# A change to a kernel

A Trainium2 kernel in raw Bass. Each change is traced through the code before it is run; then its result is given, and at the end why.

## The inputs

From the reference program:

~~~python
kernel_name = 'mk_seq_postln_d2_jaxref_r8_638d07'
~~~

The reference program's inputs, by name, type and shape:

~~~text
L0_attn_x: float32 [4, 1024, 128]
L0_attn_Wq: float32 [128, 1024]
L0_attn_bq: float32 [1024]
L0_attn_Wk: float32 [128, 1024]
L0_attn_bk: float32 [1024]
L0_attn_Wv: float32 [128, 1024]
L0_attn_bv: float32 [1024]
L0_attn_Wo: float32 [1024, 128]
L0_ffn_w1_w: float32 [512, 128]
L0_ffn_w1_s: float32 [512]
L0_ffn_w2_w: float32 [512, 128]
L0_ffn_w2_s: float32 [512]
L0_ffn_h1_w: float32 [512, 512]
L0_ffn_h1_s: float32 [512]
L0_ffn_h2_w: float32 [512, 512]
L0_ffn_h2_s: float32 [512]
L0_ffn_w3_w: float32 [128, 512]
L0_ffn_w3_s: float32 [128]
L1_attn_in_proj_w: float32 [512, 128]
L1_attn_conv_w: float32 [256, 1, 4]
L1_attn_conv_b: float32 [256]
L1_attn_x_proj_w: float32 [40, 256]
L1_attn_dt_proj_w: float32 [256, 8]
L1_attn_dt_proj_b: float32 [256]
L1_attn_A_log: float32 [256, 16]
L1_attn_D_param: float32 [256]
L1_attn_out_proj_w: float32 [128, 256]
L1_ffn_W1: float32 [512, 128]
L1_ffn_b1: float32 [512]
L1_ffn_W2: float32 [128, 512]
L1_ffn_b2: float32 [128]
~~~

## The kernel

This version passes the check below. Parts that the changes do not touch are left out, as marked.

~~~python
from contextlib import ExitStack
import concourse.bass as bass
from concourse import mybir
ALU = mybir.AluOpType
ACT = mybir.ActivationFunctionType
AX = mybir.AxisListType
F32 = mybir.dt.float32
F32R = mybir.dt.float32r
BF16 = mybir.dt.bfloat16
P = 128
BANK = 512
BATCH, CTX, D = 4, 1024, 128
TOK = BATCH * CTX
HEADS, DK = 16, 64
PAIRS = HEADS // 2
CHUNKS = TOK // BANK
TILES = BANK // P
HID = 512
EPS = 1e-5
WQ, WK, WV = 0, 256, 512
WBQ, WBK, WBV = 640, 642, 644
WCOLS = 772
def attention(nc, xT, wpk, ident, mask, ot_d):
    ITERS = BATCH * PAIRS
    NT = CTX // P
# ... lines 26 to 37 left out
    def copied(who, s, upto=None):
        n = sum(e == who for u in range(s) for _, _, _, e in pieces(u))
        return n + sum(e == who for _, _, _, e in pieces(s)[:upto or 0])
    ACOP, DCOP = copied("act", STEPS), copied("dve", STEPS)
    def last_copy(s, bank):
        for u in range(s - 1, -1, -1):
            for k, (b, _, _, e) in enumerate(pieces(u)):
# ... lines 45 to 50 left out
    with ExitStack() as ctx:
        def sb(name, shape, dt):
            return ctx.enter_context(nc.sbuf_tensor(name, shape, dt))
        def sem(name):
            return ctx.enter_context(nc.semaphore(name))
# ... lines 56 to 72 left out
        idf = sb("a_idf", [P, P], F32)
# ... lines 74 to 76 left out
        ps = ctx.enter_context(nc.psum_tensor("a_ps", [P, 2, 1024], F32))
# ... lines 78 to 109 left out
        def _(sp):
            sp.dma_start(idf[:, :], ident).then_inc(const_in, 16)
# ... lines 112 to 133 left out
        def _(pool):
            def split_weights(i):
                pool.wait_ge(w_in, 16 * (i + 1))
                pool.sem_inc(held, 1)
# ... lines 138 to 142 left out
                pool.sem_inc(held, 1)
                pool.tensor_scalar(wh[:, :], w[:, 0:512], 1.0, 1.0, ALU.mult, ALU.mult).then_inc(w_scaled, 1)
                pool.wait_ge(w_scaled, 3 * i + 3)
                pool.tensor_tensor(wl[:, :], w[:, 0:512], wh[:, :].bitcast(F32),
                                   ALU.subtract).then_inc(w_split, 1)
            def normalise(it, j):
                pool.wait_ge(rinv_done, STEPS * it + j + 1)
                pool.sem_inc(held, 1)
# ... lines 151 to 154 left out
            def body(it, last):
                for s in range(STEPS):
                    if not last or s + LAG - 1 < STEPS:
                        normalise(it, s + LAG - 1)
                    if s == 4 and not last:
                        pool.wait_ge(pj_done, UNITS + PJ * it)
                        split_weights(it + 1)
# ... lines 162 to 164 left out
            with pool.Fori(0, ITERS - 1) as it:
                body(it, False)
            body(ITERS - 1, True)
        @block.scalar
        def _(act):
# ... lines 170 to 172 left out
            def project_hi(g, m, n):
# ... lines 174 to 176 left out
                dst = (qs if query else kh)[:, h, cols]
                bias = w[:, (WBQ if query else WBK) + h:(WBQ if query else WBK) + h + 1]
                act.activation(dst, pj[:, :], ACT.Identity, bias=bias).then_inc(pj_hi, 1)
# ... lines 180 to 187 left out
            def copy_pieces(it, s):
                h, t = s // NT, s % NT
                dst = pt0 if t < 4 else pt1
                for bank, j0, n, who in pieces(s):
                    if who == "act":
                        act.wait_ge(t_done, STEPS * it + s + 1)
                        act.activation(dst[:, h, j0:j0 + n, (t % 4) * P:(t % 4 + 1) * P], pt[:, bank, 0:n, :],
                                       ACT.Copy).then_inc(t_act, 1)
            def copy_output(it, c):
                act.wait_ge(pv_done, 2 * it + c + 1)
                act.wait_ge(o_out[c], 16 * it)
                act.activation(ots[:, c, :], po[:, :], ACT.Copy).then_inc(o_copied, 1)
            def body(it, last):
                for s in range(STEPS):
                    copy_pieces(it, s)
                    if not last or s + LAG < STEPS:
                        exps(it, s + LAG)
                    if not last:
                        for n in SLOT_UNIT.get(s, []):
                            project_hi(UNITS + PJ * it + n, UNITS * (it + 1) + n - 2, n)
                    if s == PV0_SLOT:
                        copy_output(it, 0)
                copy_output(it, 1)
# ... lines 211 to 214 left out
            with act.Fori(0, ITERS - 1) as it:
                body(it, False)
            body(ITERS - 1, True)
        @block.tensor
        def _(pe):
            def project(g, n, b):
                h, query, half = unit(n)
                cols = slice((WQ if query else WK) + P * h, (WQ if query else WK) + P * (h + 1))
                pe.wait_ge(pj_free, g)
                at = b * CTX + half * BANK
                moving = [x[:, bass.ds(at, BANK)] for x in (xh, xl)]
                pe.matmul(pj[:, :], wh[:, cols], moving[0], start=True, stop=False)
                pe.matmul(pj[:, :], wh[:, cols], moving[1], start=False, stop=False)
                pe.matmul(pj[:, :], wl[:, cols], moving[0], start=False, stop=True).then_inc(pj_done, 1)
# ... lines 229 to 236 left out
            def scores(it, j):
# ... lines 238 to 241 left out
                for lo in range(0, width(t), BANK):
                    hi = min(lo + BANK, width(t))
                    dst = ps[:, j % 2, lo:hi]
                    diag = t >= 4 and hi == width(t)
                    pe.matmul(dst, q, kh[:, h, lo:hi], start=True, stop=False)
                    m = pe.matmul(dst, q, kl[:, h, lo:hi], start=False, stop=not diag)
# ... lines 248 to 251 left out
            def transposes(it, s):
                pe.wait_ge(norm_done, STEPS * it + s + 1)
                t = s % NT
                for bank, j0, n, who in pieces(s):
# ... lines 256 to 262 left out
                    for k in range(n):
                        j = j0 + k
                        m = pe.transpose(pt[:, bank, k, :], p[:, s % 4, j * P:(j + 1) * P], idf[:, :])
                m.then_inc(t_done, 1)
            def outputs(it, c):
                last = NT + 4 * c + 3
                pe.wait_ge(t_act, ACOP * it + copied("act", last + 1))
                pe.wait_ge(t_dve, DCOP * it + copied("dve", last + 1))
# ... lines 271 to 273 left out
                src = pt1 if c else pt0
                blocks = 4 * c + 4
                for j in range(blocks):
                    lo = max(0, (j - 4) * P)
                    for h in range(2):
                        m = pe.matmul(po[h * DK:(h + 1) * DK, lo:BANK], v[:, j, h * DK:(h + 1) * DK],
                                      src[:, h, j, lo:BANK], start=(j == 0), stop=(j == blocks - 1))
                m.then_inc(pv_done, 1)
            def body(it, last):
                for s in range(STEPS):
                    if not last or s + LAG < STEPS:
                        scores(it, s + LAG)
                    transposes(it, s)
                    for half in SLOT_V.get(s, []):
                        values(it, half)
                    if not last:
                        for n in SLOT_UNIT.get(s, []):
                            if n == 2:
                                pe.wait_ge(w_split, it + 2)
                            project(UNITS + PJ * it + n, n, (it + 1) // PAIRS)
                    if s == PV0_SLOT:
                        outputs(it, 0)
                outputs(it, 1)
            pe.wait_ge(x_lo, BATCH)
            pe.wait_ge(w_split, 1)
            for n in range(2, PJ):
                project(n - 2, n, 0)
# ... lines 301 to 304 left out
            with pe.Fori(0, ITERS - 1) as it:
                body(it, False)
            body(ITERS - 1, True)
        @block.vector
        def _(dve):
            dve.wait_ge(const_in, 32)
            dve.tensor_copy(idb[:, :], idf[:, :]).then_inc(const_ok, 1)
            dve.tensor_copy(mkb[:, :], mkf[:, :]).then_inc(const_ok, 1)
            for b in range(BATCH):
                dve.wait_ge(x_hi, b + 1)
                cols = slice(b * CTX, (b + 1) * CTX)
                dve.tensor_tensor(xl[:, cols], xb[:, b % 2, :], xh[:, cols].bitcast(F32),
                                  ALU.subtract).then_inc(x_lo, 1)
            def project_lo(m, n):
# ... lines 319 to 322 left out
                dst = (qs if query else kl)[rows, h, cols]
                hi = (qs if query else kh)[rows, h, cols].bitcast(F32)
                at = (WBQ if query else WBK) + h
                dve.scalar_tensor_tensor(dst, pj[rows, :], w[rows, at:at + 1], hi, ALU.add,
                                         ALU.subtract).then_inc(pj_free, 1)
# ... lines 328 to 342 left out
            def copy_pieces(it, s):
                h, t = s // NT, s % NT
                dst = pt0 if t < 4 else pt1
                for bank, j0, n, who in pieces(s):
                    if who == "dve":
                        dve.wait_ge(t_done, STEPS * it + s + 1)
                        dve.tensor_copy(dst[:, h, j0:j0 + n, (t % 4) * P:(t % 4 + 1) * P],
                                        pt[:, bank, 0:n, :]).then_inc(t_dve, 1)
            def body(it, last):
                for s in range(STEPS):
                    if not last or s + LAG < STEPS:
                        maxima(it, s + LAG)
                    if not last or s + LAG - 1 < STEPS:
                        inverse(it, s + LAG - 1)
                    copy_pieces(it, s)
                    for half in SLOT_V.get(s, []):
                        values(it, half)
                    if not last:
                        for n in SLOT_UNIT.get(s, []):
                            project_lo(UNITS * (it + 1) + n - 2, n)
            for n in range(2, PJ):
                project_lo(n - 2, n)
            for j in range(LAG):
                maxima(0, j)
                if j < LAG - 1:
                    inverse(0, j)
            with dve.Fori(0, ITERS - 1) as it:
                body(it, False)
            body(ITERS - 1, True)
def gated_ffn(nc, ot_d, x_tok, wo, w_in, w_hid, w_out, scales, s3, ident, y_d):
    KC = HID // P
# ... lines 374 to 379 stand in the diff
        def sem(name):
            return ctx.enter_context(nc.semaphore(name))
# ... lines 382 to 388 stand in the diff
        hl = sb("f_hl", [P, 2, KC, HID], F32R)
        w3h = sb("f_w3h", [P, KC, P], F32R)
        w3l = sb("f_w3l", [P, KC, P], F32R)
        sc = sb("f_sc", [P, 4, KC], F32)
        s3b = sb("f_s3b", [P, P], F32)
        idf = sb("f_idf", [P, P], F32)
        half = sb("f_half", [P, TILES], F32)
        r1 = sb("f_r1", [P, TILES, P], F32)
        r2 = sb("f_r2", [P, TILES, P], F32)
# ... lines 398 to 403 left out
        ah = sb("f_ah", [P, 3, KC, BANK], F32R)
        al = sb("f_al", [P, 3, KC, BANK], F32R)
        y2 = sb("f_y2", [P, TILES, P], F32)
        st = sb("f_st", [P, TILES, 6], F32)
        mv = sb("f_mv", [P, TILES, 2], F32)
        ve = sb("f_ve", [P, TILES], F32)
        rstd = sb("f_rstd", [P, TILES], F32)
        pu = ctx.enter_context(nc.psum_tensor("f_pu", [P, 4, BANK], F32))
        py = ctx.enter_context(nc.psum_tensor("f_py", [P, TILES, P], F32))
        pz = ctx.enter_context(nc.psum_tensor("f_pz", [P, TILES, P], F32))
        held = sem("f_held")
        c_in = sem("f_c_in")
        raw_in = sem("f_raw_in")
        raw_hi = sem("f_raw_hi")
        raw_lo = sem("f_raw_lo")
        half_ok = sem("f_half_ok")
        ot_in = sem("f_ot_in")
        xt_in = sem("f_xt_in")
        wo_done = sem("f_wo_done")
        chain = sem("f_chain")
        pow_done = sem("f_pow_done")
        tr_done = sem("f_tr_done")
        tr_hi = sem("f_tr_hi")
        tr_lo = sem("f_tr_lo")
        u_done = sem("f_u_done")
        gate_ok = sem("f_gate_ok")
        prod_ok = sem("f_prod_ok")
        gelu_ok = sem("f_gelu_ok")
        hi_ok = sem("f_hi_ok")
        lo_ok = sem("f_lo_ok")
        z_done = sem("f_z_done")
        x1_ok = sem("f_x1_ok")
        y_out = sem("f_y_out")
        WEIGHTS = [(w12h[:, 0, :], w12l[:, 0, :], HID), (w12h[:, 1, :], w12l[:, 1, :], HID),
# ... lines 438 to 458 stand in the diff
            sp.dma_start(xt[:, :, :], x_tok[1]).then_inc(xt_in, 16)
            with sp.Fori(0, CHUNKS - 2) as i:
                sp.wait_ge(wo_done, i + 2)
                sp.dma_start(ot[:, :, :], ot_d[i + 2]).then_inc(ot_in, 16)
                sp.wait_ge(chain, LINKS * i + LN1 + 1)
                sp.dma_start(xt[:, :, :], x_tok[i + 2]).then_inc(xt_in, 16)
                sp.wait_ge(chain, LINKS * i + LN1 + LINKS)
                sp.dma_start(y_d[i], y2[:, :, :]).then_inc(y_out, 16)
# ... lines 467 to 473 stand in the diff
                pool.wait_ge(chain, at)
                pool.tensor_tensor(rstd[:, :], ve[:, :], half[:, :], ALU.pow).then_inc(pow_done, 1)
            def split(i, k):
                layer = k // KC
                if layer == 0:
                    pool.wait_ge(prod_ok, KC * i + k + 1)
                else:
                    pool.wait_ge(gelu_ok, 2 * KC * i + k - KC + 1)
# ... lines 482 to 527 stand in the diff
        @block.tensor
        def _(pe):
            def project(n):
                pe.wait_ge(ot_in, 16 * (n + 1))
                if not isinstance(n, int):
                    pe.wait_ge(tr_lo, n)
                for t in range(TILES):
                    for r in range(PAIRS):
                        m = pe.matmul(py[:, t, :], ot[:, r, t * P:(t + 1) * P], wo_s[:, r, :],
                                      start=(r == 0), stop=(r == PAIRS - 1))
                m.then_inc(wo_done, 1)
            def transposes(n, at):
                pe.wait_ge(chain, at)
                for t in range(TILES):
                    m = pe.transpose(py[:, t, :], x1n[:, t, :], idf[:, :])
                m.then_inc(tr_done, 1)
            def unit(i, u, wh, wl, xh, xl):
                dst = pu[:, u % 4, :]
                n = len(wh)
                for k in range(n):
                    pe.matmul(dst, wh[k], xh[k], start=(k == 0), stop=False)
# ... lines 549 to 555 stand in the diff
                    if u >= 4:
                        if second:
# ... lines 558 to 573 stand in the diff
                        pe.wait_ge(lo_ok, 3 * KC * i + 2 * KC)
                    cols = slice(m * P, (m + 1) * P)
                    unit(i, KC + k, [hh[:, layer - 1, j, cols] for j in range(KC)],
# ... lines 577 to 585 stand in the diff
                        pe.matmul(pz[:, t, :], ah[:, 2, j, cols], w3h[:, j, :], start=(j == 0), stop=False)
                        pe.matmul(pz[:, t, :], al[:, 2, j, cols], w3h[:, j, :], start=False, stop=False)
                        m = pe.matmul(pz[:, t, :], ah[:, 2, j, cols], w3l[:, j, :], start=False, stop=(j == KC - 1))
                m.then_inc(z_done, 1)
# ... lines 590 to 604 stand in the diff
                    m = dve.bn_stats(st[:, t, :], r[:, t, :])
                m.then_inc(chain, 1)
                dve.wait_ge(chain, at + 1)
                dve.sem_inc(held, 1)
                for t in range(TILES):
                    m = dve.bn_aggr(mv[:, t, :], st[:, t, :])
                m.then_inc(chain, 1)
                dve.wait_ge(chain, at + 2)
                dve.tensor_scalar(ve[:, :], mv[:, :, 1], EPS, None, ALU.add).then_inc(chain, 1)
                dve.wait_ge(pow_done, n + 1)
                for t in range(TILES):
                    m = dve.tensor_scalar(dst[:, t, :], r[:, t, :], mv[:, t, 0:1], rstd[:, t:t + 1],
                                          ALU.subtract, ALU.mult)
                m.then_inc(chain, 1)
            def norm1(i, n, at):
                dve.wait_ge(wo_done, i + 1)
                dve.wait_ge(xt_in, 16 * (i + 1))
                dve.tensor_tensor(r1[:, :, :], py[:, :, :], xt[:, :, :], ALU.add).then_inc(chain, 1)
                norm(r1, x1n, n, at + 1)
            def tokens_lo(n):
                dve.wait_ge(tr_hi, n + 1)
                dve.tensor_tensor(x1l[:, :], py[:, :, :].rearrange("p t d -> p (t d)"), x1h[:, :].bitcast(F32),
                                  ALU.subtract).then_inc(tr_lo, 1)
            def split(i, k):
# ... lines 629 to 661 stand in the diff
def state_space(nc, y_d, w_proj, conv, w_x, w_dt, a_log, w_out, sel, ident, z_d):
    NB = 2
    NS = 16
    STEPS = NB * NS
    NT = CTX // P
    HALVES = CTX // BANK
    KW = 4
    CB, CD, CT = KW, KW + 1, KW + 2
    PE_PRE = 16
    ACT_PRE = 26
    DVE_PRE = 22
    LINKS = 9
    with ExitStack() as ctx:
        def sb(name, shape, dt):
            return ctx.enter_context(nc.sbuf_tensor(name, shape, dt))
        def sem(name):
            return ctx.enter_context(nc.semaphore(name))
# ... lines 679 to 681 left out
        raw = sb("m_raw", [P, 2 * NS * P], F32)
# ... lines 683 to 689 left out
        wo_s = sb("m_wo", [P, NB, P], F32)
        sl = sb("m_sl", [P, 2 * NS, P], F32R)
        idf = sb("m_idf", [P, P], F32)
# ... lines 693 to 713 left out
        ps = ctx.enter_context(nc.psum_tensor("m_ps", [P, 8 * BANK], F32))
        pb, pc, px, py = (ps[:, k * CTX:(k + 1) * CTX] for k in range(4))
# ... lines 716 to 718 left out
        c_in = sem("m_c_in")
        raw_in = sem("m_raw_in")
        raw_hi = sem("m_raw_hi")
        raw_lo = sem("m_raw_lo")
# ... lines 723 to 737 left out
        chain = sem("m_chain")
# ... lines 739 to 743 left out
        def _(sp):
# ... lines 745 to 747 left out
            def store(b):
                sp.wait_ge(chain, LINKS * (b + 1))
# ... lines 750 to 752 left out
            for k, (src, n) in enumerate(((w_proj, 4 * P), (w_dt, NB * P), (sel, 2 * NS * P))):
                if k:
                    sp.wait_ge(raw_lo, k)
                sp.dma_start(raw[:, 0:n], src).then_inc(raw_in, 16)
                if k == 0:
                    sp.dma_start(cv[:, :, :], conv).then_inc(c_in, 16)
                    sp.dma_start(wx[:, :, :], w_x).then_inc(c_in, 16)
                    sp.dma_start(av[:, :], a_log).then_inc(c_in, 16)
                    sp.dma_start(wo_s[:, :, :], w_out).then_inc(c_in, 16)
                    sp.dma_start(idf[:, :], ident).then_inc(c_in, 16)
            with sp.Fori(0, BATCH - 1) as b:
                sp.wait_ge(chain, LINKS * b + 5)
# ... lines 765 to 769 left out
        def _(pool):
            pool.memset(mhalf[:, :], -0.5).then_inc(mh_ok, 1)
            pool.wait_ge(mh_ok, 1)
            with pool.Fori(0, BATCH) as b:
# ... lines 774 to 780 left out
                pool.wait_ge(chain, LINKS * b + 8)
                pool.tensor_tensor(rstd[:, :], ve[:, :], mhalf[:, :], ALU.pow).then_inc(pow_done, 1)
        @block.scalar
        def _(act):
            for k, (dst, n) in enumerate(((wph[:, :], 4 * P), (wdh[:, :], NB * P),
                                          (sl[:, :, :].rearrange("p a b -> p (a b)"), 2 * NS * P))):
                act.wait_ge(raw_in, 16 * (k + 1))
                act.activation(dst, raw[:, 0:n], ACT.Copy).then_inc(raw_hi, 1)
            act.wait_ge(c_in, 80)
            act.activation(av[:, :], av[:, :], ACT.Exp).then_inc(a_exp, 1)
            with act.Fori(0, BATCH) as b:
                P0, A0, D0, S0 = PE_PRE * b, ACT_PRE * b, DVE_PRE * b, STEPS * b
                for half in range(HALVES):
                    cols = slice(half * BANK, (half + 1) * BANK)
                    act.wait_ge(pe_pre, P0 + half + 1)
                    act.activation(xh[:, cols], bank(half), ACT.Copy).then_inc(act_pre, 1)
                for u in range(4):
                    act.wait_ge(pe_pre, P0 + 3 + u)
                    at = KW - 1 + (u % 2) * BANK
                    act.activation(xin[:, u // 2, at:at + BANK], bank(2 + u), ACT.Copy).then_inc(act_pre, 1)
                for u in range(4):
                    act.wait_ge(pe_pre, P0 + 7 + u)
                    at = (u % 2) * BANK
                    act.activation(sz[:, u // 2, at:at + BANK], bank(6 + u), ACT.Silu).then_inc(act_pre, 1)
# ... lines 805 to 807 left out
                for half in range(HALVES):
                    cols = slice(half * BANK, (half + 1) * BANK)
                    act.wait_ge(pe_pre, P0 + 11 + half)
                    act.activation(xs[0:DK, cols], bank(2 + half)[0:DK, :], ACT.Copy).then_inc(act_pre, 1)
# ... lines 812 to 821 left out
                for k in range(STEPS):
# ... lines 823 to 833 left out
                    act.activation(cs[:, k % 2, :], pc, ACT.Copy).then_inc(c_copied, 1)
        @block.tensor
        def _(pe):
            pe.wait_ge(c_in, 80)
            pe.wait_ge(raw_lo, 2)
            pe.wait_ge(raw_hi, 3)
            with pe.Fori(0, BATCH) as b:
                P0, A0, D0, S0 = PE_PRE * b, ACT_PRE * b, DVE_PRE * b, STEPS * b
                pe.wait_ge(xt_in, 16 * HALVES * (b + 1))
                pe.wait_ge(chain, LINKS * b)
                for t in range(NT):
                    m = pe.transpose(ps[:, t * P:(t + 1) * P], xt[:, t, :], idf[:, :])
                    if t % TILES == TILES - 1:
                        m.then_inc(pe_pre, 1)
                for u in range(8):
                    cols = slice((u // 2) * P, (u // 2 + 1) * P)
                    at = slice((u % 2) * BANK, (u % 2 + 1) * BANK)
# ... lines 851 to 853 left out
                    pe.matmul(bank(2 + u), wph[:, cols], xh[:, at], start=True, stop=False)
                    pe.matmul(bank(2 + u), wph[:, cols], xl[:, at], start=False, stop=False)
                    pe.matmul(bank(2 + u), wpl[:, cols], xh[:, at], start=False, stop=True).then_inc(pe_pre, 1)
# ... lines 857 to 882 left out
                def add_up(k):
                    c, n = k // NS, k % NS
                    pe.wait_ge(hc_done, S0 + k + 1)
                    if k == NS:
                        pe.wait_ge(chain, LINKS * b + 1)
                    if k == 0:
                        pe.wait_ge(act_pre, A0 + 22)
                    for half in range(HALVES):
                        cols = slice(half * BANK, (half + 1) * BANK)
                        m = pe.matmul(py[:, cols], idf[:, :], hc[:, k % 2, cols], start=(n == 0), stop=(n == NS - 1))
# ... lines 893 to 900 left out
                pe.wait_ge(chain, LINKS * b + 4)
                for t in range(NT):
                    cols = slice(t * P, (t + 1) * P)
                    for c in range(NB):
                        m = pe.matmul(pb[:, cols], yz[:, c, cols], wo_s[:, c, :], start=(c == 0), stop=(c == NB - 1))
                m.then_inc(o_done, 1)
        @block.vector
        def _(dve):
            for k, (lo, hi, n) in enumerate(((wpl[:, :], wph[:, :], 4 * P), (wdl[:, :], wdh[:, :], NB * P))):
                dve.wait_ge(raw_hi, k + 1)
                dve.tensor_tensor(lo, raw[:, 0:n], hi.bitcast(F32), ALU.subtract).then_inc(raw_lo, 1)
# ... lines 912 to 915 left out
            with dve.Fori(0, BATCH) as b:
                P0, A0, D0, S0, L0 = PE_PRE * b, ACT_PRE * b, DVE_PRE * b, STEPS * b, LINKS * b
                for half in range(HALVES):
                    cols = slice(half * BANK, (half + 1) * BANK)
                    dve.wait_ge(act_pre, A0 + half + 1)
                    dve.tensor_tensor(xl[:, cols], bank(half), xh[:, cols].bitcast(F32), ALU.subtract).then_inc(dve_pre, 1)
# ... lines 922 to 929 left out
                for half in range(HALVES):
                    cols = slice(half * BANK, (half + 1) * BANK)
                    dve.wait_ge(act_pre, A0 + 13 + half)
                    dve.tensor_tensor(xs[DK:P, cols], bank(2 + half)[0:DK, :], xs[0:DK, cols].bitcast(F32),
                                      ALU.subtract).then_inc(dve_pre, 1)
                for c in range(NB):
                    at = D0 + 12 + 5 * c
                    dve.wait_ge(act_pre, A0 + 24 + 2 * c)
                    dve.tensor_scalar(dtx[:, c, :], ex[:, c, :], 1.0, None, ALU.add).then_inc(dve_pre, 1)
                    dve.wait_ge(dve_pre, at + 1)
                    dve.scalar_tensor_tensor(dtx[:, c, :], dtx[:, c, :], -1.0, ex[:, c, :], ALU.add,
                                             ALU.subtract).then_inc(dve_pre, 1)
                    dve.wait_ge(dve_pre, at + 2)
                    dve.tensor_tensor(dt[:, c, :], dt[:, c, :], dtx[:, c, :], ALU.subtract).then_inc(dve_pre, 1)
                    dve.wait_ge(dve_pre, at + 3)
                    dve.tensor_tensor(dt[:, c, :], dt[:, c, :], rl[:, c, :], ALU.add).then_inc(dve_pre, 1)
                    dve.wait_ge(dve_pre, at + 4)
                    dve.tensor_tensor(dtx[:, c, :], dt[:, c, :], xc[:, c, :], ALU.mult).then_inc(dve_pre, 1)
                dve.wait_ge(dve_pre, D0 + DVE_PRE)
                def gated(c):
                    dve.wait_ge(y_acc, S0 + NS * (c + 1))
                    dve.scalar_tensor_tensor(yz[:, c, :], xc[:, c, :], cv[:, c, CD:CD + 1], py, ALU.mult,
                                             ALU.add).then_inc(chain, 1)
                    dve.wait_ge(chain, L0 + 2 * c + 1)
                    dve.tensor_tensor(yz[:, c, :], yz[:, c, :], sz[:, c, :], ALU.mult).then_inc(chain, 1)
                for k in range(STEPS):
# ... lines 956 to 959 left out
                    if k == NS + 1:
                        gated(0)
# ... lines 962 to 967 left out
                gated(1)
# ... lines 969 to 975 left out
                dve.sem_inc(held, 1)
# ... lines 977 to 983 left out
                for t in range(NT):
                    m = dve.tensor_scalar(y3[:, t, :], r[:, t, :], mv[:, t, 0:1], rstd[:, t:t + 1], ALU.subtract, ALU.mult)
                m.then_inc(chain, 1)
def ternary_ffn(nc, z_d, w1, w2, b1, b2, ident, out):
    KC = HID // P
    ROUNDS = CHUNKS // 2
    LINKS = 7
    with ExitStack() as ctx:
        def sb(name, shape, dt):
            return ctx.enter_context(nc.sbuf_tensor(name, shape, dt))
        def sem(name):
            return ctx.enter_context(nc.semaphore(name))
        wr = sb("t_wr", [P, 2, HID], F32)
        above = sb("t_above", [P, 2, HID], F32)
        below = sb("t_below", [P, 2, HID], F32)
        wq = sb("t_wq", [P, 2, HID], F32R)
# ... lines 1000 to 1002 left out
        idf = sb("t_idf", [P, P], F32)
# ... lines 1004 to 1019 left out
        pu = ctx.enter_context(nc.psum_tensor("t_pu", [P, KC, BANK], F32))
# ... lines 1021 to 1023 left out
        c_in = sem("t_c_in")
# ... lines 1025 to 1035 left out
        lo_ok = sem("t_lo_ok")
        z_done = sem("t_z_done")
        chain = sem("t_chain")
        pow_done = sem("t_pow_done")
        y_out = [sem(f"t_y_out{i}") for i in range(2)]
        block = ctx.enter_context(nc.Block())
        def rounds(engine, body):
            with engine.Fori(0, ROUNDS - 1) as g:
                body(g, False)
            body(ROUNDS - 1, True)
        @block.sync
        def _(sp):
            for dst, src in ((wr[:, 0, :], w1), (wr[:, 1, :], w2), (idf[:, :], ident), (bv1[:, :], b1), (bv2[:, :], b2)):
                sp.dma_start(dst, src).then_inc(c_in, 16)
            for s in range(2):
                sp.dma_start(xt[:, s], z_d[s]).then_inc(xt_in[s], 16)
                sp.sem_inc(y_out[s], 16)
            def body(g, last):
                for s in range(2):
                    if not last:
                        sp.wait_ge(xb_ok, 2 * g + s + 1)
                        sp.dma_start(xt[:, s], z_d[2 * g + 2 + s]).then_inc(xt_in[s], 16)
                for s in range(2):
                    sp.wait_ge(chain, LINKS * (g + 1) + 6 + s)
                    sp.dma_start(out[2 * g + s], y[:, s]).then_inc(y_out[s], 16)
            rounds(sp, body)
            for s in range(2):
                sp.wait_ge(y_out[s], 16 * (ROUNDS + 1))
        @block.gpsimd
        def _(pool):
            def residual(g, s, first):
                pool.wait_ge(xt_in[s], 16 * (g + 1))
                pool.wait_ge(tr_done, 2 * g + s + 1)
                if not first:
                    pool.wait_ge(chain, LINKS * g + s + 1)
                pool.tensor_tensor(xb[:, s], xt[:, s], bv2[:, :].unsqueeze(1).to_broadcast([P, TILES, P]),
                                   ALU.add).then_inc(xb_ok, 1)
            def body(g, last):
                for s in range(2):
                    for k in range(KC):
                        pool.wait_ge(relu_ok, KC * (2 * g + s) + k + 1 + KC)
                        pool.sem_inc(held, 1)
                        pool.tensor_scalar(hh[:, s, k, :], hf[:, s, k, :], 1.0, 1.0, ALU.mult, ALU.mult).then_inc(hi_ok, 1)
                for s in range(2):
                    if not last:
                        residual(g + 1, s, False)
                pool.wait_ge(chain, LINKS * (g + 1) + 5)
                pool.tensor_tensor(rstd[:, :], ve[:, :], mhalf[:, :], ALU.pow).then_inc(pow_done, 1)
# ... lines 1084 to 1086 left out
            pool.wait_ge(c_in, 80)
            for s in range(2):
                residual(0, s, True)
            rounds(pool, body)
        @block.scalar
        def _(act):
            def tokens_hi(i, s):
                act.wait_ge(tr_done, i + 1)
                act.activation(xh[:, s, :], pt[:, s].rearrange("p t d -> p (t d)"), ACT.Copy).then_inc(tr_hi, 1)
            def body(g, last):
                for s in range(2):
                    for k in range(KC):
                        act.wait_ge(u_done, KC * (2 * g + s) + k + 1)
                        act.activation(hf[:, s, k, :], pu[:, k, :], ACT.Relu, bias=bv1[:, k:k + 1]).then_inc(relu_ok, 1)
                for s in range(2):
                    if not last:
                        tokens_hi(2 * g + 2 + s, s)
            act.sem_inc(relu_ok, KC)
            act.wait_ge(c_in, 80)
            for s in range(2):
                tokens_hi(s, s)
            rounds(act, body)
        @block.tensor
        def _(pe):
            def transposes(g, s):
                pe.wait_ge(xt_in[s], 16 * (g + 1))
                for t in range(TILES):
                    m = pe.transpose(pt[:, s, t, :], xt[:, s, t, :], idf[:, :])
                m.then_inc(tr_done, 1)
            def body(g, last):
                for s in range(2):
                    i = 2 * g + s
                    pe.wait_ge(tr_lo, i + 1)
                    for k in range(KC):
                        pe.wait_ge(relu_ok, KC * i + k + 1)
                        cols = slice(k * P, (k + 1) * P)
                        pe.matmul(pu[:, k, :], wq[:, 0, cols], xh[:, s, :], start=True, stop=False)
                        pe.matmul(pu[:, k, :], wq[:, 0, cols], xl[:, s, :], start=False, stop=True).then_inc(u_done, 1)
                for s in range(2):
                    if not last:
                        transposes(g + 1, s)
                for s in range(2):
                    pe.wait_ge(lo_ok, KC * (2 * g + s + 1))
                    pe.wait_ge(chain, LINKS * g + s + 1)
                    for t in range(TILES):
                        cols = slice(t * P, (t + 1) * P)
                        for k in range(KC):
                            pe.matmul(pz[:, s, t, :], hh[:, s, k, cols], wq[:, 1, k * P:(k + 1) * P], start=(k == 0), stop=False)
                            m = pe.matmul(pz[:, s, t, :], hl[:, s, k, cols], wq[:, 1, k * P:(k + 1) * P], start=False, stop=(k == KC - 1))
                    m.then_inc(z_done, 1)
            pe.wait_ge(c_in, 80)
# ... lines 1138 to 1143 left out
            rounds(pe, body)
        @block.vector
        def _(dve):
            def tokens_lo(i, s):
                dve.wait_ge(tr_hi, i + 1)
                dve.tensor_tensor(xl[:, s, :], pt[:, s].rearrange("p t d -> p (t d)"), xh[:, s, :].bitcast(F32),
                                  ALU.subtract).then_inc(tr_lo, 1)
            def body(g, last):
                for s in range(2):
                    for k in range(KC):
                        dve.wait_ge(hi_ok, KC * (2 * g + s) + k + 1)
                        dve.tensor_tensor(hl[:, s, k, :], hf[:, s, k, :], hh[:, s, k, :].bitcast(F32),
                                          ALU.subtract).then_inc(lo_ok, 1)
                for s in range(2):
                    if not last:
                        tokens_lo(2 * g + 2 + s, s)
                at = LINKS * (g + 1)
                for s in range(2):
                    dve.wait_ge(z_done, 2 * g + s + 1)
                    dve.wait_ge(xb_ok, 2 * g + s + 1)
                    dve.tensor_tensor(r[:, s], pz[:, s], xb[:, s], ALU.add).then_inc(chain, 1)
                for s in range(2):
                    dve.wait_ge(chain, at + 1 + s)
                    for t in range(TILES):
                        m = dve.bn_stats(st[:, TILES * s + t, :], r[:, s, t, :])
                m.then_inc(chain, 1)
                dve.wait_ge(chain, at + 3)
                dve.sem_inc(held, 1)
                for t in range(2 * TILES):
                    m = dve.bn_aggr(mv[:, t, :], st[:, t, :])
                m.then_inc(chain, 1)
                dve.wait_ge(chain, at + 4)
                dve.tensor_scalar(ve[:, :], mv[:, :, 1], EPS, None, ALU.add).then_inc(chain, 1)
                dve.wait_ge(pow_done, g + 1)
                for s in range(2):
                    dve.wait_ge(y_out[s], 16 * (g + 1))
                    for t in range(TILES):
                        at_t = TILES * s + t
                        m = dve.tensor_scalar(y[:, s, t, :], r[:, s, t, :], mv[:, at_t, 0:1],
                                              rstd[:, at_t:at_t + 1], ALU.subtract, ALU.mult)
                    m.then_inc(chain, 1)
            dve.sem_inc(chain, LINKS)
            dve.wait_ge(c_in, 80)
# ... lines 1187 to 1189 left out
            dve.tensor_scalar(th[:, 0, :], pz[:, 0, 0, 0:2], 1.0 / (D * HID), EPS, ALU.mult, ALU.add).then_inc(q_dve, 1)
# ... lines 1191 to 1200 left out
            for j in range(2):
                dve.tensor_tensor(wq[:, j, :], above[:, j, :], below[:, j, :], ALU.subtract).then_inc(q_dve, 1)
            for s in range(2):
                tokens_lo(s, s)
            rounds(dve, body)
def program(nc, x_tok, xT, wpk, mask, wo, w_in, w_hid, w_out, scales, s3, w_proj, conv, w_x, w_dt, a_log,
            w_mix, sel, w1, w2, b1, b2, ident, out):
    ot_d = nc.dram_tensor("attended", [CHUNKS, P, PAIRS, BANK], F32, kind="Internal").ap()
    y_d = nc.dram_tensor("after_gated", [CHUNKS, P, TILES, P], F32, kind="Internal").ap()
    z_d = nc.dram_tensor("after_mixer", [CHUNKS, P, TILES, P], F32, kind="Internal").ap()
    attention(nc, xT, wpk, ident, mask, ot_d)
    gated_ffn(nc, ot_d, x_tok, wo, w_in, w_hid, w_out, scales, s3, ident, y_d)
    state_space(nc, y_d, w_proj, conv, w_x, w_dt, a_log, w_mix, sel, ident, z_d)
    ternary_ffn(nc, z_d, w1, w2, b1, b2, ident, out)
def kernel(**inputs):
# ... lines 1216 to 1225 left out
    for pair in range(PAIRS):
        both = slice(2 * DK * pair, 2 * DK * (pair + 1))
        for h in range(2):
            cols = slice(DK * (2 * pair + h), DK * (2 * pair + h + 1))
            for k in range(2):
                at = slice(P * h + DK * k, P * h + DK * (k + 1))
                rows = slice(DK * k, DK * (k + 1))
                wpk[pair, :, WQ:WQ + 256][:, at] = t["L0_attn_Wq"][:, cols]
                wpk[pair, :, WK:WK + 256][:, at] = t["L0_attn_Wk"][:, cols]
# ... lines 1235 to 1247 left out
    for lo in (0, DK):
        w_dt[lo:lo + 8] = t["L1_attn_dt_proj_w"].T
        for n in range(32):
            sel[lo + 8 + n, n] = 1.0
    arrays = {
        "x_tok": x.reshape(CHUNKS, TILES, P, D).transpose(0, 2, 1, 3),
# ... lines 1254 to 1256 left out
        "wo": tiled(t["L0_attn_Wo"]),
# ... lines 1258 to 1273 left out
        "ident": np.eye(P, dtype=np.float32),
# ... lines 1275 to 1278 left out
    out = nc.dram_tensor("tokens_out", [CHUNKS, P, TILES, P], F32, kind="ExternalOutput").ap()
    program(nc, *args, out)
    got = run_bass_kernel_spmd(nc, [arrays], core_ids=[0]).results[0]["tokens_out"]
    return got.reshape(CHUNKS, P, TILES, D).transpose(0, 2, 1, 3).reshape(BATCH, CTX, D)
~~~

## The check

Each version is built for the chip and then run in the instruction-level simulator with its race detector on. The run must end, and the outputs must be finite and agree with the reference within bounds. A version can fail by a data race, a semaphore race, a deadlock, NaN or inf, wrong values, a read of memory that it has not written, or a refusal by the build. The simulator fills memory that was never written with NaN and refuses most reads of bytes that still belong to an earlier tile.

## Change 1, to the kernel above

~~~diff
--- before.py
+++ after.py
@@ -374,6 +374,7 @@
     UN = 4 * KC
     LN1, LN2 = 5, 6
     LINKS = LN1 + LN2
+    LATE = 3 * KC - 2
     with ExitStack() as ctx:
         def sb(name, shape, dt):
             return ctx.enter_context(nc.sbuf_tensor(name, shape, dt))
@@ -382,7 +383,7 @@
         ot = sb("f_ot", [P, PAIRS, BANK], F32)
         xt = sb("f_xt", [P, TILES, P], F32)
         wo_s = sb("f_wo", [P, PAIRS, P], F32)
-        raw = sb("f_raw", [P, KC * HID], F32)
+        raw = sb("f_raw", [P, 2 * HID + 2 * KC * HID + KC * P], F32)
         w12h = sb("f_w12h", [P, 2, HID], F32R)
         w12l = sb("f_w12l", [P, 2, HID], F32R)
         hh = sb("f_hh", [P, 2, KC, HID], F32R)
@@ -438,21 +439,24 @@
                    (hh[:, 0], hl[:, 0], KC * HID), (hh[:, 1], hl[:, 1], KC * HID),
                    (w3h[:, :, :], w3l[:, :, :], KC * P)]
         SOURCES = [w_in[0], w_in[1], w_hid[0], w_hid[1], w_out]
+        RAW, at = [], 0
+        for _, _, n in WEIGHTS:
+            RAW.append(raw[:, at:at + n])
+            at += n
         def flat(ap):
             return ap if len(ap.shape) == 2 else ap.rearrange("p a b -> p (a b)")
         block = ctx.enter_context(nc.Block())
         @block.sync
         def _(sp):
+            sp.dma_start(wo_s[:, :, :], wo).then_inc(c_in, 16)
             sp.dma_start(ot[:, :, :], ot_d[0]).then_inc(ot_in, 16)
             sp.dma_start(xt[:, :, :], x_tok[0]).then_inc(xt_in, 16)
-            sp.dma_start(wo_s[:, :, :], wo).then_inc(c_in, 16)
+            sp.dma_start(idf[:, :], ident).then_inc(c_in, 16)
             sp.dma_start(sc[:, :, :], scales).then_inc(c_in, 16)
             sp.dma_start(s3b[:, :], s3).then_inc(c_in, 16)
-            sp.dma_start(idf[:, :], ident).then_inc(c_in, 16)
-            for k, (src, (hi, lo, n)) in enumerate(zip(SOURCES, WEIGHTS)):
-                if k:
-                    sp.wait_ge(raw_lo, k)
-                sp.dma_start(raw[:, 0:n], src).then_inc(raw_in, 16)
+            for src, dst in zip(SOURCES, RAW):
+                sp.dma_start(dst, src).then_inc(raw_in, 16)
+            sp.sem_inc(y_out, 16)
             sp.wait_ge(wo_done, 1)
             sp.dma_start(ot[:, :, :], ot_d[1]).then_inc(ot_in, 16)
             sp.wait_ge(chain, 1)
@@ -467,7 +471,7 @@
             for i in (CHUNKS - 2, CHUNKS - 1):
                 sp.wait_ge(chain, LN1 + LINKS * (i + 1) - (LN1 if i == CHUNKS - 1 else 0))
                 sp.dma_start(y_d[i], y2[:, :, :]).then_inc(y_out, 16)
-            sp.wait_ge(y_out, 16 * CHUNKS)
+            sp.wait_ge(y_out, 16 * (CHUNKS + 1))
         @block.gpsimd
         def _(pool):
             def power(n, at):
@@ -482,46 +486,62 @@
                 pool.sem_inc(held, 1)
                 pool.tensor_scalar(ah[:, layer, k % KC, :], act_f[:, k % 4, :], 1.0, 1.0, ALU.mult,
                                    ALU.mult).then_inc(hi_ok, 1)
-            def body(i, last):
-                pool.wait_ge(chain, LINKS * i + LN1)
+            def keep(at):
+                pool.wait_ge(chain, at)
                 pool.sem_inc(held, 1)
                 pool.tensor_scalar(x1[:, :, :], x1n[:, :, :], 1.0, 1.0, ALU.mult, ALU.mult).then_inc(x1_ok, 1)
-                for k in range(KC):
+            def body(i, last):
+                for k in range(KC, 2 * KC):
                     split(i, k)
                 if not last:
                     power(2 * i + 1, LINKS * i + LN1 + 4)
-                for k in range(KC, 3 * KC):
+                for k in range(2 * KC, 3 * KC):
                     split(i, k)
+                if not last:
+                    for k in range(KC):
+                        split(i + 1, k)
+                    keep(LINKS * i + 2 * LN1 + 2)
                 power(2 * i + (1 if last else 2), LINKS * i + LN1 + (0 if last else LN1) + 5)
             pool.memset(half[:, :], -0.5).then_inc(half_ok, 1)
             pool.wait_ge(half_ok, 1)
             power(0, 4)
+            keep(LN1)
+            for k in range(KC):
+                split(0, k)
             with pool.Fori(0, CHUNKS - 1) as i:
                 body(i, False)
             body(CHUNKS - 1, True)
         @block.scalar
         def _(act):
-            for k, (hi, lo, n) in enumerate(WEIGHTS):
+            def weights_hi(k):
                 act.wait_ge(raw_in, 16 * (k + 1))
-                act.activation(flat(hi), raw[:, 0:n], ACT.Copy).then_inc(raw_hi, 1)
+                act.activation(flat(WEIGHTS[k][0]), RAW[k], ACT.Copy).then_inc(raw_hi, 1)
             def tokens_hi(n):
                 act.wait_ge(tr_done, n + 1)
                 act.activation(x1h[:, :], py[:, :, :].rearrange("p t d -> p (t d)"), ACT.Copy).then_inc(tr_hi, 1)
-            def body(i, last):
+            def gates(i):
                 for m in range(KC):
                     act.wait_ge(u_done, UN * i + 2 * m + 1)
                     if m >= 2:
                         act.wait_ge(prod_ok, KC * i + m - 1)
                     act.activation(gate[:, m % 2, :], pu[:, (2 * m) % 4, :], ACT.Silu,
                                    scale=sc[:, 0, m:m + 1]).then_inc(gate_ok, 1)
+            def body(i, last):
                 for k in range(KC, 3 * KC):
                     act.wait_ge(u_done, UN * i + KC + k + 1)
                     act.wait_ge(lo_ok, 3 * KC * i + k - 3)
                     act.activation(act_f[:, k % 4, :], pu[:, (KC + k) % 4, :], ACT.Gelu,
                                    scale=sc[:, 1 + k // KC, k % KC:k % KC + 1]).then_inc(gelu_ok, 1)
-                    if k == 2 * KC - 1 and not last:
+                    if k == LATE and not last:
                         tokens_hi(i + 1)
+                if not last:
+                    gates(i + 1)
+            for k in range(3):
+                weights_hi(k)
             tokens_hi(0)
+            for k in (3, 4):
+                weights_hi(k)
+            gates(0)
             with act.Fori(0, CHUNKS - 1) as i:
                 body(i, False)
             body(CHUNKS - 1, True)
@@ -549,7 +569,7 @@
                     pe.matmul(dst, wh[k], xl[k], start=False, stop=False)
                     m = pe.matmul(dst, wl[k], xh[k], start=False, stop=(k == n - 1))
                 m.then_inc(u_done, 1)
-            def body(i, last):
+            def gated(i, first):
                 pe.wait_ge(tr_lo, i + 1)
                 for u in range(2 * KC):
                     m, second = u // 2, u % 2
@@ -558,16 +578,15 @@
                             pe.wait_ge(prod_ok, KC * i + m - 1)
                         else:
                             pe.wait_ge(gate_ok, KC * i + m - 1)
-                    else:
-                        pe.wait_ge(gelu_ok, 2 * KC * i)
+                    elif not first:
+                        pe.wait_ge(gelu_ok, 2 * KC * (i - 1) + KC + u + 1)
                     cols = slice(m * P, (m + 1) * P)
                     unit(i, u, [w12h[:, second, cols]], [w12l[:, second, cols]], [x1h[:, :]], [x1l[:, :]])
-                if not last:
-                    project(i + 1)
+            def body(i, last):
                 for k in range(KC, 3 * KC):
                     layer, m = k // KC, k % KC
                     if layer == 1:
-                        pe.wait_ge(prod_ok, KC * (i + 1))
+                        pe.wait_ge(prod_ok, KC * i + 2 + m // 2 + 1)
                         pe.wait_ge(lo_ok, 3 * KC * i + KC)
                     else:
                         pe.wait_ge(gelu_ok, 2 * KC * i + m + 1)
@@ -577,9 +596,14 @@
                          [hl[:, layer - 1, j, cols] for j in range(KC)],
                          [ah[:, layer - 1, j, :] for j in range(KC)], [al[:, layer - 1, j, :] for j in range(KC)])
                     if k == 2 * KC - 1 and not last:
+                        project(i + 1)
+                    if k == LATE and not last:
                         transposes(i + 1, LINKS * i + 2 * LN1)
+                if not last:
+                    gated(i + 1, False)
                 pe.wait_ge(lo_ok, 3 * KC * (i + 1))
-                pe.wait_ge(chain, LINKS * i)
+                if last:
+                    pe.wait_ge(chain, LINKS * i)
                 for t in range(TILES):
                     cols = slice(t * P, (t + 1) * P)
                     for j in range(KC):
@@ -590,15 +614,18 @@
             pe.wait_ge(c_in, 64)
             project(0)
             transposes(0, LN1)
+            pe.wait_ge(raw_lo, 2)
+            gated(0, True)
             pe.wait_ge(raw_lo, len(WEIGHTS))
             with pe.Fori(0, CHUNKS - 1) as i:
                 body(i, False)
             body(CHUNKS - 1, True)
         @block.vector
         def _(dve):
-            for k, (hi, lo, n) in enumerate(WEIGHTS):
+            def weights_lo(k):
+                hi, lo, _ = WEIGHTS[k]
                 dve.wait_ge(raw_hi, k + 1)
-                dve.tensor_tensor(flat(lo), raw[:, 0:n], flat(hi).bitcast(F32), ALU.subtract).then_inc(raw_lo, 1)
+                dve.tensor_tensor(flat(lo), RAW[k], flat(hi).bitcast(F32), ALU.subtract).then_inc(raw_lo, 1)
             def norm(r, dst, n, at):
                 dve.wait_ge(chain, at)
                 for t in range(TILES):
@@ -629,33 +656,46 @@
                 dve.wait_ge(hi_ok, 3 * KC * i + k + 1)
                 dve.tensor_tensor(al[:, k // KC, k % KC, :], act_f[:, k % 4, :],
                                   ah[:, k // KC, k % KC, :].bitcast(F32), ALU.subtract).then_inc(lo_ok, 1)
-            def body(i, last):
+            def products(i, first):
                 for m in range(KC):
                     dve.wait_ge(u_done, UN * i + 2 * m + 2)
                     dve.wait_ge(gate_ok, KC * i + m + 1)
+                    if not first:
+                        dve.wait_ge(lo_ok, 3 * KC * i - KC + m + 1)
                     dve.scalar_tensor_tensor(act_f[:, m % 4, :], pu[:, (2 * m + 1) % 4, :], sc[:, 1, m:m + 1],
                                              gate[:, m % 2, :], ALU.mult, ALU.mult).then_inc(prod_ok, 1)
                     if m:
                         split(i, m - 1)
                 split(i, KC - 1)
+            def body(i, last):
                 at = LINKS * i + LN1
+                for k in range(KC, 2 * KC):
+                    split(i, k)
                 if not last:
                     dve.wait_ge(x1_ok, i + 1)
                     norm1(i + 1, 2 * i + 1, at)
                     at = at + LN1
-                for k in range(KC, 3 * KC):
+                for k in range(2 * KC, 3 * KC):
                     split(i, k)
-                    if k == 2 * KC - 1 and not last:
+                    if k == LATE and not last:
                         tokens_lo(i + 1)
+                if not last:
+                    products(i + 1, False)
                 dve.wait_ge(z_done, i + 1)
                 dve.tensor_tensor(r2[:, :, :], pz[:, :, :], s3b[:, :].unsqueeze(1).to_broadcast([P, TILES, P]),
                                   ALU.mult).then_inc(chain, 1)
                 dve.wait_ge(chain, at + 1)
                 dve.tensor_tensor(r2[:, :, :], r2[:, :, :], x1[:, :, :], ALU.add).then_inc(chain, 1)
-                dve.wait_ge(y_out, 16 * i)
+                dve.wait_ge(y_out, 16 * (i + 1))
                 norm(r2, y2, 2 * i + (1 if last else 2), at + 2)
+            weights_lo(0)
+            weights_lo(1)
             norm1(0, 0, 0)
+            weights_lo(2)
             tokens_lo(0)
+            weights_lo(3)
+            products(0, True)
+            weights_lo(4)
             with dve.Fori(0, CHUNKS - 1) as i:
                 body(i, False)
             body(CHUNKS - 1, True)
~~~

### Trace

1. The diff, in order.
- `LATE = 3 * KC - 2` is 10, with KC=4, UN=16, LINKS=11, CHUNKS=8.
- `raw` grows to 5632 floats. `RAW` cuts it into slices of 512, 512, 2048, 2048 and 512.
- SP: the constant loads are reordered. The five weight loads lose `sp.wait_ge(raw_lo, k)`. `y_out` gets an initial 16, and its final wait is 16*9.
- Pool: `keep` writes x1. The layer 0 splits of chunk i+1 move into body i.
- Act: `weights_hi`, with `tokens_hi(0)` between weight pieces; `gates(i+1)` at the end of body i; `tokens_hi` at k=10.
- PE: `gated(i+1)` comes before the z matmuls, `project` stays after k=7, transposes move to k=10, and the pu waits and the pz wait change.
- DVE: `weights_lo` is spread out, norm1 moves after the layer 1 splits, and `products(i+1)` comes before z.

2. Space. `raw` goes from 8192 to 22528 bytes per partition, a growth of 14336. Other printed buffers: ot 16384, hh and hl 32768, ah and al 49152. With the small tensors and about 20 KiB of activations left out, the sum is near 167 KB, more than 40 KB below the usable size. The slices end at 5632, exactly the width.

3. Weight loads. SP now issues `sp.dma_start(dst, src).then_inc(raw_in, 16)` five times with nothing between. Act runs `act.wait_ge(raw_in, 16 * (k + 1))` and then reads `RAW[k]`. Is 16 proof that piece 0 landed? Before, load k waited for `raw_lo >= k`, which came through Act's read and DVE's subtract of the previous piece, so one load was in flight. Now five share one counter. The Trainium skill's DMA page says that two in-flight DMAs sharing a semaphore can meet a wait with the later one's early engine completions, and that completion is not FIFO per issuing engine. Piece 1 (256 KiB) may contribute some of the first 16 while an engine of piece 0 is outstanding. So the waits at 16, 32, 48 and 64 can be met by different increments; only 80 is unambiguous. `act.activation(flat(WEIGHTS[k][0]), RAW[k], ACT.Copy)` for k=0 has no other guard. The wait for k=4 closes that piece only. This suspicion stays open as a fault.

4. Other DMA semaphores. c_in has four loads, and PE waits for 64, the full total. `ot_d[1]` waits for wo_done 1, hence after ot_in 16. `x_tok[1]` waits for chain 1, after xt_in 16. For y_out, DVE waits `16 * (i + 1)`: the initial 16 plus i stores. Store i needs chain 11i+16, which comes after that wait, so no later store can supply it. For i=0 only `sem_inc` counts. The end total of 144 fits eight stores plus 16.

5. Start-up order. DVE: lo(0), lo(1), norm1 (chain 1 to 5), lo(2), tokens_lo(0), lo(3), products(0), lo(4). Act: hi(0..2), tokens_hi(0), hi(3), hi(4), gates(0). PE: project, transposes at chain 5, raw_lo 2, gated(0), raw_lo 5. Gated units 0 to 3 start freely. u=4 needs gate_ok 1 and u=5 needs prod_ok 1. Pool does power(0) at chain 4, keep at 5, then splits. Nothing forms a cycle: lo(4) needs hi(4) and products(0), and neither needs raw_lo 5. sc is covered through tr_done, since PE waited for c_in 64.

6. Counts of chain in body i. norm1(i+1) ends at 11i+10, the r2 multiply is 11i+11, the add 11i+12, stats 13, aggregate 14, ve 15, y2 16. Pool's first power waits for 11i+9 (ve of norm1), keep for 11i+12, the second power for 11i+15. SP waits for 11i+6 and 11i+16. At i=7, at=82, power waits for 87 and SP for 88, which is DVE's last increment.

7. Does keep overwrite x1 too early, or lose x1n? It waits for 11i+12, so chunk i's add has read x1. norm1(i+2) later waits `x1_ok` at i+2, which is this copy. In the last body no x1_ok wait exists; the x1 copy made in body 6 precedes Pool's power, whose pow_done 15 DVE awaited at the end of body 6. That guards the read.

8. pu banks. Unit 8 follows gated units in banks 0 to 3. `KC * i + 2 + m // 2 + 1` gives 3,3,4,4, matching units 4, 5 (product 2) and 6, 7 (product 3). A product implies its gate read. Units 12 to 15 wait for gelu 8i+1..4. gated(i+1), u=0..3, waits for 8i+5+u, the readers of units 12 to 15. Body 0 gives 5..8, body 3 gives 29..32, body 6 gives 53..56. Each bank is free when reused.

9. gate, act_f, ah and al. gates(i+1) m=0 overwrites a slot read by product 2 of chunk i; Act's earlier gelu came through a unit that required all four. products(i+1) waits for lo_ok 12i+9+m, and lo_ok follows hi_ok, so both readers of act_f are done. split(i+1,0) of layer 0 follows u_done 16(i+1)+2, after PE's layer 1 reads. Layer 2 splits of chunk i+1 follow units issued after z(i). Increment order stays 12i+k+1 on both counters.

10. py and pz. project(i+1) waits for tr_lo i+1. Transposes wait for chain 11i+10, after the r1 add read py. tokens_hi follows tr_done and tokens_lo follows tr_hi. For pz, non-last bodies drop the wait for 11i, but the transposes in the same body already waited for 11i+10. The last body keeps 77, exactly body 6's read of pz.

11. Deadlock across body i. PE k=10 needs lo_ok 12i+8 and gelu 3; then transposes need norm1, which needs project (already issued), Pool's power after splits 4 to 7, and x1_ok. DVE does split 8 to 10, then tokens_lo, which needs Act's tokens_hi after gelu k=10, all available. gelu k=11 needs lo_ok 12i+8. gated(i+1), gates, products and Pool's splits feed one another in order; z follows, then keep and power. No cycle.

12. Weighing. Counts, banks and buffers of the rotated pipeline close. The remaining fault is step 3: waits for partial totals of `raw_in` with five loads in flight. It is visible already at k=0, the first wait in this phase that it touches, and is a matter of ordering rather than schedule luck for a checker of semaphores. The data access behind it would race as a consequence, but the ambiguous wait is met first. The forecast is a semaphore race; the doubt is whether the detector treats loads issued on one queue as ordered.

Verdict before the run: it fails with a semaphore race (chance of passing: 27 in 100).

### Result

The version failed with a semaphore race.

~~~text
SemaphoreRace: Activation (I-1750) waits for semaphore $128 f_raw_in >= 16, which can be met by SP (I-1564) (incremented it to 16) and also by SP (I-1568) (incremented it to 80): on hardware the wait may pass after either.
~~~

## Trying a fix

Step 3 found it: Activation I-1750 is the k=0 wait on `f_raw_in >= 16`; SP I-1564 brings 16 and I-1568 brings 80, first and fifth of five unguarded loads. Each piece needs its own semaphore, keeping all loads in flight; no other printed wait repeats the slip.

~~~diff
--- before.py
+++ after.py
@@ -415,5 +415,5 @@
         held = sem("f_held")
         c_in = sem("f_c_in")
-        raw_in = sem("f_raw_in")
+        raw_in = [sem(f"f_raw_in{k}") for k in range(5)]
         raw_hi = sem("f_raw_hi")
         raw_lo = sem("f_raw_lo")
@@ -455,6 +455,6 @@
             sp.dma_start(sc[:, :, :], scales).then_inc(c_in, 16)
             sp.dma_start(s3b[:, :], s3).then_inc(c_in, 16)
-            for src, dst in zip(SOURCES, RAW):
-                sp.dma_start(dst, src).then_inc(raw_in, 16)
+            for k, (src, dst) in enumerate(zip(SOURCES, RAW)):
+                sp.dma_start(dst, src).then_inc(raw_in[k], 16)
             sp.sem_inc(y_out, 16)
             sp.wait_ge(wo_done, 1)
@@ -515,5 +515,5 @@
         def _(act):
             def weights_hi(k):
-                act.wait_ge(raw_in, 16 * (k + 1))
+                act.wait_ge(raw_in[k], 16)
                 act.activation(flat(WEIGHTS[k][0]), RAW[k], ACT.Copy).then_inc(raw_hi, 1)
             def tokens_hi(n):
~~~

Each of the five semaphores receives one increment of 16 from one load, so a wait for 16 has a single source. DVE's reads follow through `raw_hi`, and the slices are disjoint. The cost is four more semaphores; the printed stages open theirs in an `ExitStack`, so the 256 on the core, of which some are reserved, should suffice. The rotated pipeline has not yet run past this wait, but recounting `chain`, `prod_ok`, `lo_ok` and `gelu_ok` finds no second fault, so passing is likely. Chance of passing: 86 in 100.

The patched version passed the check.

The patched version passed, which confirms the cause for the simulator; it was not run on a chip. The patch cures the fault: each wait has one load's full 16, and all five loads may still be in flight together. It adds four semaphores and gives up no part of the change. No other printed wait shows the same slip, but some DMAs are left out, among them those behind `w_in` and `o_out` in `attention` and `xt_in` in `state_space`.

## Why change 1 failed

By the Trainium skill's DMA page, the engines that carry a load finish independently, and completion is not FIFO per issuing engine. A partial total of a semaphore that several loads in flight share can therefore mix their increments, and only the full total is proof.

Before the change, `sp.wait_ge(raw_lo, k)` held load k until Act had copied the previous piece and DVE had subtracted it, so each total named one load.

A chip could be harmed: Act may copy stale weight bytes. The page records such stale reads in one test program; this kernel was not run there.

The trace in hindsight. The forecast was right, and by the true cause; step 3 decided it. One statement in step 1 is false: `project` does not stay after k=7. Before the change `project(i + 1)` stood ahead of the loop over k, before k=4, and the diff moves it to `if k == 2 * KC - 1 and not last:`. The slip does not touch the verdict, and steps 10 and 11 argue from waits that hold at the new place. Step 4's chain 11i+16 for store i holds for stores 0 to 6 only; store 7 needs chain 88, as step 6 has it, and that too comes after DVE's wait. Among the recounts that hold are chain 11i+6 to 11i+16, gelu 8i+5 to 8i+8 and lo_ok 12i+9+m. Step 2's sum near 167 KB rested partly on left-out allocations. Step 12's doubt, whether loads issued on one queue count as ordered, is settled by the message for this wait: their increments on the shared semaphore do not. The trace named no second fault. The patched version's pass bears out steps 4 to 11 as to the outcome, for the simulator only, since the lines of the rotated pipeline stand in it unchanged.

To carry over. When a change lets several DMAs that share a semaphore be in flight at once, check every wait on a partial total of it. Such a wait is safe where each increment that it does not count is ordered after the wait, or after the increments that it counts. Otherwise, by the Trainium skill's DMA page, each DMA in flight needs its own semaphore, or the wait must be for the full total.
